# A change to a kernel

A Trainium2 kernel in raw Bass. Each change is traced through the code before it is run; then its result is given, and at the end why.

## The inputs

From the reference program:

~~~python
kernel_name = 'mk_seq_postln_d2_jaxref_r8_7e7147'
~~~

The reference program's inputs, by name, type and shape:

~~~text
L0_attn_x: float32 [4, 1024, 128]
L0_attn_w_qkv: float32 [128, 384]
L0_attn_w_out: float32 [128, 128]
L0_ffn_w1_w: float32 [512, 128]
L0_ffn_w1_s: float32 [512]
L0_ffn_w2_w: float32 [512, 128]
L0_ffn_w2_s: float32 [512]
L0_ffn_h1_w: float32 [512, 512]
L0_ffn_h1_s: float32 [512]
L0_ffn_h2_w: float32 [512, 512]
L0_ffn_h2_s: float32 [512]
L0_ffn_w3_w: float32 [128, 512]
L0_ffn_w3_s: float32 [128]
L1_attn_Wq: float32 [1024, 128]
L1_attn_Wk: float32 [256, 128]
L1_attn_Wv: float32 [256, 128]
L1_attn_Wo: float32 [128, 1024]
L1_ffn_W_gate: float32 [128, 8]
L1_ffn_W_in: float32 [8, 128, 512]
L1_ffn_b_in: float32 [8, 512]
L1_ffn_W_out: float32 [8, 512, 128]
L1_ffn_b_out: float32 [8, 128]
~~~

## The kernel

This version passes the check below. Parts that the changes do not touch are left out, as marked.

~~~python
from contextlib import ExitStack
import numpy as np
import concourse.bass as bass
from concourse import mybir
F32 = mybir.dt.float32
BF16 = mybir.dt.bfloat16
U32 = mybir.dt.uint32
ALU = mybir.AluOpType
ACT = mybir.ActivationFunctionType
AX = mybir.AxisListType
P = 128
B, T, C = 4, 1024, 128
NT = B * T
# ... lines 14 to 16 left out
NU = B * (H0 // HQ)
# ... lines 18 to 44 left out
GROUPS = exp_plan()
NG = len(GROUPS)
# ... lines 47 to 51 left out
FIRST_STEP = [GROUP_OF.index(g) for g in range(NG)]
# ... lines 53 to 58 left out
EARLY = 3
PER_GROUP = [HALF_ITEM - EARLY, 3, 2, 2, 2, 2, 3]
assert HALF_GROUP <= CHAIN_SLOT < NG - 1 and sum(PER_GROUP) + EARLY == NI - 1
def max_work(g, first, before_last, last):
# ... lines 63 to 66 left out
    at = EARLY + sum(PER_GROUP[:g])
# ... lines 68 to 71 left out
LATE = ["wo0", "w1", "w2", "h12", "w3", "s1", "s2", "sh1", "sh2", "s3", "wq", "wk", "wv", "wo1", "wo1s",
        "mask1", "qdec", "kdec", "bdec", "wgate", "b_in", "iota",
        "before", "token", "region", "upto", "multiples", "number"]
ARENA = 40128
NEAR = 36960
NE, TOPK = 8, 2
REGION = NT + P
# ... lines 79 to 85 stand in the diff
        def sb(name, shape, dt=F32):
            return ctx.enter_context(nc.sbuf_tensor(name, shape, dt))
        def sem(name):
            return ctx.enter_context(nc.semaphore(name))
        banks = ctx.enter_context(nc.psum_tensor("banks", [P, 8, 512], F32))
        q_parts = nc.dram_tensor("q_parts", [NU, HQ, PARTS * D0, T], BF16, kind="Internal").ap()
        k_parts = nc.dram_tensor("k_parts", [NU, HQ, PARTS * D0, T], BF16, kind="Internal").ap()
        rows = nc.dram_tensor("rows", [NE * REGION + NE * P, ROW], F32, kind="Internal").ap()
        best = nc.dram_tensor("best", [TOPK * NT + 2 * NE * P, C], F32, kind="Internal").ap()
        att_t = nc.dram_tensor("att_t", [NU, HQ, D0, T], F32, kind="Internal").ap()
        att_s = nc.dram_tensor("att_s", [NU, HQ, D0, T], F32, kind="Internal").ap()
        ident = sb("ident", [P, P])
# ... lines 98 to 101 left out
        late = {n: sb(n, list(a[n].shape)) for n in LATE}
        arena = sb("arena", [P, ARENA])
        def carve(memory, size):
            at = [0]
            def view(shape, dt=F32):
                n = int(np.prod(shape[1:]))
                words = n if dt == F32 else n // 2
                v = memory[:, at[0]:at[0] + words]
                at[0] += words
                assert at[0] <= size, at
                if dt != F32:
                    v = v.bitcast(dt)
                if len(shape) > 2:
                    names = " ".join("abcd"[:len(shape) - 1])
                    v = v.rearrange(f"p ({names}) -> p {names}", **dict(zip("abcd", shape[1:])))
                return v
            return view
# ... lines 119 to 145 left out
        CST = 3
# ... lines 147 to 166 left out
        s_hold = sem("s_hold")
# ... lines 168 to 175 left out
        s_zero, s_zeroed = sem("s_zero"), sem("s_zeroed")
# ... lines 177 to 209 left out
        k_all = view([P, 2, 512])
# ... lines 211 to 225 left out
        x3 = x3_rows[:, 0, :, 0:C]
        res = view([P, B, P])
# ... lines 228 to 230 left out
        w_in = view([P, NE, 512 + C])
# ... lines 232 to 240 left out
        base = view([P, NE])
# ... lines 242 to 244 left out
        sent = view([P, TOPK * B]).bitcast(U32)
        idx8 = view([P, B, 8]).bitcast(U32)
        NITER = T // P + 2
        w_dn = late["h12"][:, :, :, :].rearrange("p i k m -> p (i k m)").rearrange("p (e m) -> p e m", e=NE)
        b_in = late["b_in"][:, :].rearrange("p (e m) -> p e m", e=NE)
# ... lines 250 to 264 stand in the diff
        def quarter(x, k):
            return x[:, 512 * k:512 * k + 512].rearrange("p (b t) -> p b t", b=B)
        parts = [(quarter(halves[k // 4], k % 4), quarter(halves[2 + k // 4], k % 4)) for k in range(T // P)]
        best_v = best[0:TOPK * NT, :].rearrange("(r b p h e) k -> r b h p e k", r=TOPK, b=B, p=P, h=2)
# ... lines 269 to 275 stand in the diff
        s_up, s_gelu = sem("s_up"), sem("s_gelu")
        s_down, s_y, s_bias = sem("s_down"), sem("s_y"), sem("s_bias")
        s_back = [sem(f"s_back{k}") for k in range(XG)]
        s_parts = [sem(f"s_parts{k}") for k in range(T // P)]
        s_d = sem("s_d")
        s_rstd4, s_norm = sem("s_rstd4"), sem("s_norm")
        s_out = sem("s_result")
# ... lines 283 to 286 left out
        s_line = {n: sem(f"s_{n}") for n in lines}
        s_off = sem("s_off")
        class Tape:
            def __init__(self, eng, me, it, live, before):
                self.eng, self.me, self.it, self.live, self.before = eng, me, it, live, before
                self.count = {n: 0 for n in lines}
                self.where = {}
                self.seen = {}
                self.null = 0
# ... lines 296 to 301 stand in the diff
                    if self.before is None:
                        return
                    line, k = self.before.where[name]
                    k -= self.before.count[line]
                else:
                    line, k = self.where[name]
                if self.seen.get(line, -10 ** 6) >= k:
                    return
                self.seen[line] = k
                unit = 1 if line in ("pe", "act", "dve", "pool") else 16
                per = self.before.count[line] if self.before else 0
                value = ((self.it - 2 * (line == "scat")) * per + k) * unit
                if isinstance(value, int) and value <= 0:
                    return
                self.eng.wait_ge(s_line[line], value)
                if self.me == "sp":
                    self.eng.sem_inc(s_hold, 1)
            def flush(self):
                if self.null:
                    per = self.before.count[self.me]
                    done = self.it * per + self.count[self.me] - self.null
                    if done > 0:
                        self.eng.wait_ge(s_line[self.me], done)
                    self.eng.sem_inc(s_line[self.me], self.null)
                    self.null = 0
            def do(self, who, name, needs, fn, line=None, apart=False):
                line = line or who
                unit = 1 if line == who else 16
                if self.me == who and self.eng is not None:
                    if self.part in self.live:
                        self.flush()
                        for n in needs:
                            self.wait(n)
                        if apart:
                            if who == "dve":
                                nc.vector.memset(spare, 0.0)
                            else:
                                self.eng.sem_inc(s_hold, 1)
                        fn().then_inc(s_line[line], unit)
                    elif line == who:
                        self.count[line] += 1
                        self.null += 1
                        self.where[name] = (line, self.count[line])
                        return
                    elif line != "scat":
# ... lines 347 to 353 stand in the diff
                elif self.before is None:
                    need = []
                else:
                    need = [(name, 1) for name in self.before.users[k % 8].values()]
# ... lines 358 to 363 stand in the diff
                self.held.append(self.held[len(self.held) - 8])
            def pad_banks(self):
                while len(self.held) % 8:
                    self.skip_bank()
        def mms(pairs):
            for n, (dst, l, r) in enumerate(pairs):
                ins = nc.tensor.matmul(dst, l, r, start=(n == 0), stop=(n == len(pairs) - 1), skip_group_check=True)
            return ins
        def last(gen):
# ... lines 373 to 379 stand in the diff
                nc.vector.bn_aggr(mv[:, t, :], stats[:, t, 0:6]) for t in range(B)), apart=True)
            tp.do("dve", f"var{tag}", [f"aggr{tag}"], lambda: nc.vector.tensor_scalar(
# ... lines 382 to 387 stand in the diff
        def turned(tp, tag, src, dst, dst_free, ago=0, halves=False):
            k, bk, fr = tp.bank()
            tp.do("pe", f"turn{tag}", [(f"norm{tag}", ago)] + fr, lambda: last(
                nc.tensor.transpose(bk[:, t * P:(t + 1) * P], src[:, t, :], ident[:, :]) for t in range(B)))
            tp.do("act", f"turned{tag}", [f"turn{tag}"] + dst_free, lambda: nc.scalar.copy(
                dst.rearrange("p b t -> p (b t)") if not halves else
                dst.rearrange("p n (i t) -> p (n i) t", i=2).rearrange("p (s b) t -> p s b t", b=B),
                bk if not halves else bk.rearrange("p (b s t) -> p s b t", b=B, s=2)))
            tp.free(k, f"turned{tag}")
# ... lines 397 to 402 stand in the diff
            tp.do("sp", "sum_in", [("weighed", 1)], lambda: nc.sync.dma_start(
                sum_c, sum_v[:, :, bass.ds(it * P, P)]), line="attc")
            tp.part = "front"
            tp.do("act", "x1_copy", [("turn1", 1), ("res2", 1)], lambda: nc.scalar.copy(x1, x_in))
# ... lines 407 to 618 left out
            scale_v(3)
            attend(2)
            attend(3)
            for new, old in (("scores_last", "scores3"), ("vdec_last", "vdec31"), ("qdec_last", "qdec31"),
# ... lines 623 to 628 stand in the diff
                att_c, att_c, sum_c, ALU.mult))
            tp.part = "front"
            tile2(0)
            tp.part = "rear"
            project1(1)
# ... lines 634 to 640 stand in the diff
            tp.part = "pre"
            k, bk, fr = tp.bank()
            tp.do("pe", "outproj", ["weighed"] + fr, lambda: last(
                nc.tensor.matmul(bk[:, t * P:(t + 1) * P], att_c[:, t, :], late["wo0"][:, :], start=True, stop=True)
# ... lines 645 to 676 left out
            def route():
# ... lines 678 to 696 left out
                tp.do("dve", "next_token", [("token", 1)], lambda: nc.vector.tensor_scalar(
                    late["token"][:, :], late["token"][:, :], float(P), None, ALU.add))
                tp.do("dve", "token", ["next_token"], lambda: nc.vector.tensor_copy(
                    x3_rows[:, :, :, C].bitcast(U32), late["token"][:, :].rearrange("p (r b) -> p r b", r=TOPK)))
                tp.do("dve", "weight", ["second"], lambda: nc.vector.tensor_copy(x3_rows[:, :, :, C + 1], wgt))
# ... lines 702 to 712 stand in the diff
            k, bk, fr = tp.bank()
            tp.do("pe", "down0", ["gelu2_3"] + fr, lambda: last(mms(
                [(bk[:, t * P:(t + 1) * P], hid[0][:, kk, t * P:(t + 1) * P], late["w3"][:, kk, :])
                 for kk in range(4)]) for t in range(B)))
# ... lines 717 to 728 left out
        def prepare(me):
# ... lines 730 to 733 left out
            if me == "dve":
                nc.vector.tensor_copy(below, late["before"][:, :]).then_inc(s_init, 1)
                nc.vector.tensor_copy(base, late["region"][:, :]).then_inc(s_init, 1)
            if me == "sp":
                nc.sync.dma_start(w_in[:, :, 0:512], a["w_in"].rearrange("e p m -> p e m")).then_inc(s_experts, 16)
                nc.sync.dma_start(w_in[:, :, 512:512 + C], a["b_dn"]).then_inc(s_experts, 16)
        def rear(e, me):
            left = {"pe": [(s_pv, NG * NU), (s_out0, 4), (s_cst, CST + 1)],
# ... lines 742 to 747 left out
            e.sem_inc(s_off, 1)
            if me == "sp":
                for g in range(NE):
                    e.dma_start(rows[NE * REGION + g * P:NE * REGION + (g + 1) * P, :],
                                a["padding"][(NE + g) * P:(NE + g + 1) * P, :]).then_inc(s_pad, 16)
                e.wait_ge(s_ta, QC * NU)
                for h in range(HQ):
                    for to, at in ((att_t, 32 * h), (att_s, 32 * h + D0)):
                        e.dma_start(to[NU - 1, h, :, 512:T], ta[at:at + D0, 1, :]).then_inc(s_att_end, 16)
# ... lines 757 to 764 stand in the diff
            run(1, {"pre", "front"})
            e.wait_ge(s_init, 15)
            for s, v in [(s_att_end, 1)] + [(s_att[q], NU - q) for q in range(QC)]:
                e.wait_ge(s, 16 * 2 * HQ * v)
            with e.Fori(2, NITER - 2) as it:
                run(it, {"pre", "front", "rear"})
            run(NITER - 2, {"front", "rear"})
# ... lines 772 to 886 stand in the diff
                    e.wait_ge(s_back[k], 16 * NJ)
            for c in range(NC):
                one, two = parts[c]
                if me in ("sp", "act"):
                    r = 0 if me == "sp" else 1
                    e.dma_start((one, two)[r], best_v[r, c // 2, c % 2]).then_inc(s_parts[c], 16)
                if me == "dve":
                    e.wait_ge(s_parts[c], 32)
                    nc.vector.tensor_tensor(one, one, two, ALU.add).then_inc(s_d, 1)
# ... lines 896 to 904 left out
                    nc.vector.tensor_scalar(var_e[:, c, :], mv_e[:, c, :, 1], EPS, None, ALU.add).then_inc(s_d, 1)
# ... lines 906 to 914 left out
            for c in range(NC):
                one, two = parts[c]
                if me == "act":
                    e.wait_ge(s_rstd4, 3 * c + 3)
                    for t in range(4):
                        ins = nc.scalar.activation(two[:, t, :], one[:, t, :], ACT.Identity,
                                                   bias=less_e[:, c, t:t + 1], scale=rstd_e[:, c, t:t + 1])
                    ins.then_inc(s_norm, 1)
                if me == "sp":
                    e.wait_ge(s_norm, c + 1)
# ... lines 925 to 930 stand in the diff
                ins.then_inc(s_tab, 1)
                n[0] += 1
# ... lines 933 to 960 stand in the diff
            def tokens(n):
                e.dma_start(xT[:, n, :], a["xT"][:, n * 512:(n + 1) * 512]).then_inc(s_xT[n], 16)
            for n in range(2):
                tokens(n)
            for dst, src in ((ident[:, :], a["ident"]), (pe_[:, 0, 0:P], a["mask_qk"]), (pe_[:, 1, 0:P], a["mask_kq"])):
                e.dma_start(dst, src).then_inc(s_w, 16)
# ... lines 967 to 977 left out
            def stacks(u, p, half):
                cols = slice(512 * half, 512 * half + 512)
                n = PARTS * D0
                for r in range(PARTS):
                    turn = r * D0
# ... lines 983 to 1006 left out
            for n in LATE:
                e.dma_start(late[n][:], a[n]).then_inc(s_late, 16)
# ... lines 1009 to 1036 left out
            def clear(part):
                e.wait_ge(s_zero, 1)
                n = (NZERO - NT // 512) // 2
                for k in range(NT // 512 + n * part, NT // 512 + n * part + n):
                    e.dma_start(best[512 * k:512 * k + 512, :].rearrange("(p e) k -> p e k", p=P), att_c)\
                        .then_inc(s_zeroed, 16)
            def first_in(b, s_in, done):
                e.wait_ge(s_att[0], 16 * 2 * HQ * done)
                e.wait_ge(s_zeroed, 16 * (NZERO - NT // 512))
# ... lines 1046 to 1051 left out
        def _(e):
# ... lines 1053 to 1074 left out
            def columns4(dst, lhs, rhs, start, stop):
                for c in range(0, P, 32):
                    ins = nc.tensor.matmul(dst[c:c + 32, :], lhs[:, c:c + 32], rhs, start=start, stop=stop,
                                           skip_group_check=True)
                return ins
            def item(u, p, k, i=None):
# ... lines 1081 to 1089 left out
                for at, h in enumerate(hs):
                    col = at * n if len(hs) == 4 else at * 512
                    dst = pair[k % 2].rearrange("p a c -> p (a c)")[:, col:col + n]
# ... lines 1093 to 1098 left out
            def turn_max(u):
# ... lines 1100 to 1102 left out
                dst = pair[k % 2].rearrange("p a c -> p (a c)").bitcast(BF16)
# ... lines 1104 to 1116 left out
            def times_v(u, p, g):
                qc, steps = GROUPS[g]
# ... lines 1119 to 1124 left out
                else:
                    e.wait_ge(s_exp, NS * u + FIRST_STEP[g] + len(steps))
                pieces = sorted(((h, i, pc) for i, st in enumerate(steps) for pc in [st] for h in {x[0] for x in st}))
                done = []
                for rank in range(2):
                    for h in range(HQ):
                        mine = [(FIRST_STEP[g] + i, x) for i, st in enumerate(steps) for x in st if x[0] == h]
                        if rank < len(mine):
                            s, (_, kt, q0, n, at) = mine[rank]
                            lo = q0 - 512 * qc
                            last = g + 1 == NG or GROUPS[g + 1][0] != qc
                            done.append(nc.tensor.matmul(
                                pv_bank[32 * h:32 * h + 32, lo:lo + n], va[p][:, kt, h, :],
                                pe_[:, s % NSLOT, at:at + n], start=(g in (0, 3)), stop=last,
                                skip_group_check=True))
                done[-1].then_inc(s_pv, 1)
            first_o, first_x = (pair[i][:, 0, :].rearrange("p (b t) -> p b t", b=B) for i in range(2))
            def first_product(bs):
# ... lines 1143 to 1146 left out
                for b in bs:
                    ins = nc.tensor.matmul(first_o[:, b, :], att_c[:, b, :], late["wo0"][:, :], start=True, stop=True,
                                           skip_group_check=True)
# ... lines 1150 to 1163 left out
            def unit(u, p, first, last, i):
                for g in range(NG):
                    if g == 0:
                        e.wait_ge(s_mrow, 16 * HQ * (u + 1))
                    steps = range(FIRST_STEP[g], FIRST_STEP[g] + len(GROUPS[g][1]))
                    items = max_work(g, first, isinstance(u, int) and u == NU - 2, last)
                    def next_item():
                        ahead, k = items.pop(0)
# ... lines 1172 to 1194 left out
        def _(e):
# ... lines 1196 to 1244 left out
        def _(e):
# ... lines 1246 to 1248 left out
            for dst, src in ((identb, ident[:, :]), (mask_qk, pe_[:, 0, 0:P]), (mask_kq, pe_[:, 1, 0:P])):
                nc.vector.tensor_copy(dst[:, :], src).then_inc(s_cst, 1)
            def remainder(n):
                for w in range(2):
# ... lines 1253 to 1259 left out
                    nc.vector.tensor_tensor(rest[n % 2][:, w, :], proj_bank(n, w), qk3[n % 2][w][:, 0, :],
                                            ALU.subtract).then_inc(s_r1, 1)
# ... lines 1262 to 1270 left out
            def top(u, k):
                qt, hs, k0, n = ITEMS[k]
                e.wait_ge(s_it, NI * u + k + 1)
                src = pair[k % 2].rearrange("p a c -> p (a c)")
                if len(hs) == 4:
                    src = src[:, 0:4 * n].rearrange("p (h c) -> p h c", c=n)
                else:
                    src = pair[k % 2][:, :, 0:n]
                nc.vector.tensor_reduce(mx[:, 1 if k0 else 0, qt, hs[0]:hs[-1] + 1], src, AX.X, ALU.max)\
                    .then_inc(s_itc, 1)
            def chain(u):
# ... lines 1282 to 1286 left out
                nc.vector.tensor_scalar(m3[:, :, :, 0], mm, -1.0, None, ALU.mult).then_inc(s_m, 1)
                e.wait_ge(s_m, 5 * u + 2)
                nc.vector.scalar_tensor_tensor(out=mr, in0=mm, scalar=-1.0, in1=m3[:, :, :, 0],
                                               op0=ALU.mult, op1=ALU.subtract).then_inc(s_m, 1)
# ... lines 1291 to 1293 left out
                nc.vector.tensor_tensor(m3[:, :, :, 2], mr, m3[:, :, :, 1], ALU.subtract).then_inc(s_m3, 1)
                e.sem_inc(s_m, 1)
            def rows(u):
# ... lines 1297 to 1300 left out
                src = pair[k % 2].rearrange("p a c -> p (a c)").bitcast(BF16)
# ... lines 1302 to 1321 left out
            nc.vector.tensor_tensor(late["w3"][:, :, :], late["w3"][:, :, :],
                                    late["s3"][:, :].rearrange("p (o c) -> p o c", o=1).to_broadcast([P, 4, C]),
                                    ALU.mult).then_inc(s_cst, 1)
            def first_norm(lo, hi, s_in, n):
# ... lines 1326 to 1329 left out
                nc.vector.tensor_tensor(att_c[:, bs, :], att_c[:, bs, :], sum_c[:, bs, :], ALU.mult).then_inc(s_ln0, 1)
                e.wait_ge(s_out0, 1 if lo == 0 else 3)
                nc.vector.tensor_tensor(x_in[:, bs, :], pair[0][:, 0, lo * P:hi * P].rearrange("p (b c) -> p b c", c=P),
                                        x_in[:, bs, :], ALU.add).then_inc(s_ln0, 1)
# ... lines 1334 to 1342 left out
                nc.vector.tensor_scalar(var[:, bs], mv[:, bs, 1], EPS, None, ALU.add).then_inc(s_ln0, 1)
# ... lines 1344 to 1352 left out
        def _(e):
# ... lines 1354 to 1381 left out
            for n in range(2, NCH):
                for w in range(2):
                    e.wait_ge(s_q2, 2 * n + w + 1)
                    nc.gpsimd.tensor_tensor(qk3[n % 2][w][:, 2, :], rest[n % 2][:, w, :], qk3[n % 2][w][:, 1, :],
                                            ALU.subtract).then_inc(s_q4, 1)
# ... lines 1387 to 1389 left out
            def triangle(u, g):
                steps = GROUPS[g][1]
                first_slot = FIRST_STEP[g] % NSLOT
                places = sorted({x[4] for x in steps[0] if x[1] * P == x[2]})
                e.wait_ge(s_exp, NS * u + FIRST_STEP[g] + len(steps))
                e.sem_inc(s_hold, 1)
# ... lines 1396 to 1421 left out
def layouts(x):
# ... lines 1423 to 1433 left out
    order = np.array([[4 * (2 * kp + g) + i for g in range(2)] for kp in range(2) for i in range(4)])
# ... lines 1435 to 1460 left out
    p = np.arange(P)
    a["before"] = (p[:, None] < p[None, :]).astype(f32)
    group = np.arange(TOPK * B)
    a["token"] = ((group // B) * NT + (group % B) * T - P + p[:, None]).astype(f32)
# ... lines 1465 to 1471 stand in the diff
    a["iota"] = np.broadcast_to(np.arange(8, dtype=f32), (P, 8))
    eye = np.eye(P, dtype=np.float32)
    a["ident"] = eye
    upper = np.where(np.arange(P)[:, None] >= np.arange(P)[None, :], 0.0, NEG)
# ... lines 1476 to 1489 left out
~~~

## The check

Each version is built for the chip and then run in the instruction-level simulator with its race detector on. The run must end, and the outputs must be finite and agree with the reference within bounds. A version can fail by a data race, a semaphore race, a deadlock, NaN or inf, wrong values, a read of memory that it has not written, or a refusal by the build. The simulator fills memory that was never written with NaN and refuses most reads of bytes that still belong to an earlier tile.

## Change 1, to the kernel above

~~~diff
--- before.py
+++ after.py
@@ -79,7 +79,10 @@
 NTILE = TOPK * NT // P + NE
 NZERO = (TOPK * NT + 2 * NE * P) // 512
 ROW = C + 2
-XG = 8
+XG = 12
+AHEAD = 24
+LATER = NTILE - AHEAD
+assert AHEAD % XG == 0 and P * AHEAD + NE * (P - 1) <= TOPK * B * P * (T // P - 2)
 assert NTILE % XG == 0
 def program(nc, a, out):
     with ExitStack() as ctx:
@@ -250,15 +253,22 @@
         bias = gated[:, 0, 0:2 * C].rearrange("p (n c) -> p n c", n=2)
         reuse = carve(q_all.rearrange("p a b -> p (a b)"), 8 * 512)
         x_g, y_g = reuse([P, XG, ROW]), reuse([P, XG, C])
-        x_gT, h_g = reuse([P, 4, P]), reuse([P, 2, 512])
+        x_gT, h_g = reuse([P, 4, P]), k_all
         mv_e, st_e = reuse([P, T // P, B, 2]), reuse([P, T // P, B, 8])
         var_e, rstd_e, less_e = (reuse([P, T // P, B]) for _ in range(3))
         reuse = carve(rot_ab, 4096)
-        table = reuse([P, 2 * NTILE + NE]).bitcast(U32)
-        t_count, t_tiles, t_cum = (reuse([P, NE]) for _ in range(3))
-        t_cmp, t_sq, t_ge = reuse([P, NE, T * B // P]), reuse([P, NE, NE]), reuse([P, NTILE, NE])
-        t_expert, t_skip, t_row = (reuse([P, NTILE]) for _ in range(3))
-        STEPS_TAB = 16
+        table = reuse([P, 2 * LATER + NE]).bitcast(U32)
+        t_count, t_tiles, t_cum, t_delta = (reuse([P, NE]) for _ in range(4))
+        t_start = reuse([P, NE + 1])
+        t_cmp, t_sq, t_ge = reuse([P, NE, T * B // P]), reuse([P, NE, NE]), reuse([P, LATER, NE])
+        t_expert, t_skip, t_row = (reuse([P, LATER]) for _ in range(3))
+        STEPS_TAB = 21
+        reuse = carve(arena[:, NEAR:NEAR + 1024], 1024)
+        plan = reuse([P, 2 * AHEAD]).bitcast(U32)
+        p_count, p_full, p_cum, p_taken, p_rest = (reuse([P, NE]) for _ in range(5))
+        p_cmp, p_sq, p_ge = reuse([P, NE, T * B // P]), reuse([P, NE, NE]), reuse([P, AHEAD, NE])
+        p_expert, p_skip, p_row = (reuse([P, AHEAD]) for _ in range(3))
+        STEPS_PLAN = 19
         w_now = hid_both[:, 0:4 * (512 + C)].rearrange("p (k m) -> p k m", k=4)
         halves = [q_dec.rearrange("p a i b t -> p (a i b t)"), state.rearrange("p b i d -> p (b i d)"),
                   sm.rearrange("p a t -> p (a t)"), o_t.rearrange("p b i t -> p (b i t)")]
@@ -269,7 +279,7 @@
         plain_v = best[0:NT, :].rearrange("(b c p) k -> c p b k", b=B, p=P)
         s_experts = sem("s_experts")
         s_pad = sem("s_pad")
-        s_tab = sem("s_tab")
+        s_tab, s_plan = sem("s_tab"), sem("s_plan")
         s_xg = [sem(f"s_xg{k}") for k in range(XG)]
         s_w1 = sem("s_w1")
         s_tp, s_xt = sem("s_tp"), sem("s_xt")
@@ -296,6 +306,8 @@
                 self.held = []
                 self.users = [{} for _ in range(8)]
                 self.part = None
+                self.tiles = None
+                self.two = None
             def wait(self, need):
                 name, ago = (need, 0) if isinstance(need, str) else need
                 if ago:
@@ -347,7 +359,19 @@
                         self.eng.sem_inc(s_line[line], 16)
                 self.count[line] += 1
                 self.where[name] = (line, self.count[line])
+            def narrow(self):
+                last = {}
+                for k in range(len(self.held)):
+                    last[k % 8] = self.held[k]
+                self.two = [last[6], last[7]]
+                self.turn = 0
+                return [n for b in range(6) for n in last[b]]
             def bank(self):
+                if self.two is not None:
+                    if self.part not in self.live:
+                        return None, banks[:, 6, :], []
+                    self.turn ^= 1
+                    return -1 - self.turn, banks[:, 6 + self.turn, :], self.two[self.turn]
                 k = len(self.held)
                 if k >= 8:
                     need = self.held[k - 8]
@@ -358,6 +382,11 @@
                 self.held.append(need)
                 return k, banks[:, k % 8, :], need
             def free(self, k, name):
+                if k is None:
+                    return
+                if k < 0:
+                    self.two[-1 - k] = [name]
+                    return
                 self.held[k] = [name] if self.part in self.live else self.held[k] + [name]
                 self.users[k % 8][self.part] = name
             def skip_bank(self):
@@ -373,7 +402,7 @@
             for ins in gen:
                 pass
             return ins
-        def layernorm(tp, tag, need, src, dst, dst_free):
+        def layernorm(tp, tag, need, src, dst, dst_free, mid=None):
             tp.do("dve", f"stats{tag}", [need], lambda: last(
                 nc.vector.bn_stats(stats[:, t, 0:6], src[:, t, :]) for t in range(B)))
             tp.do("dve", f"aggr{tag}", [f"stats{tag}"], lambda: last(
@@ -382,6 +411,8 @@
                 var[:, :], mv[:, :, 1], EPS, None, ALU.add))
             tp.do("pool", f"rstd{tag}", [f"var{tag}"], lambda: nc.gpsimd.tensor_tensor(
                 rstd[:, :], var[:, :], minus_half[:, :], ALU.pow))
+            if mid:
+                mid()
             tp.do("dve", f"norm{tag}", [f"rstd{tag}"] + dst_free, lambda: last(
                 nc.vector.tensor_scalar(dst[:, t, :], src[:, t, :], mv[:, t, 0:1], rstd[:, t:t + 1],
                                         ALU.subtract, ALU.mult) for t in range(B)))
@@ -397,6 +428,9 @@
         def body(tp):
             it = tp.it
             c = it - 2
+            def slot(j, *who):
+                if tp.tiles:
+                    tp.tiles.slot(j, who)
             tp.part = "pre"
             tp.do("sp", "att_in", [("outproj", 1)], lambda: nc.sync.dma_start(
                 att_c, att_v[:, :, bass.ds(it * P, P)]), line="attc")
@@ -623,6 +657,8 @@
                              ("attn_last", "pv3"), ("grow_last", "grow3"), ("kt_last", "kt1")):
                 tp.where[new] = tp.where[old]
             project1(0)
+            if tp.tiles:
+                tp.tiles.begin(tp)
             tp.part = "pre"
             tp.do("dve", "inverse", ["sum_in"], lambda: nc.vector.reciprocal(sum_c, sum_c))
             tp.do("dve", "weighed", ["inverse", "att_in"], lambda: nc.vector.tensor_tensor(
@@ -634,7 +670,15 @@
             tp.part = "front"
             tile2(1)
             tp.part = "rear"
-            layernorm(tp, 3, "res3_1", res, x3, [("scatter7", 1), ("stored", 1)])
+            if tp.tiles:
+                tp.tiles.first_up()
+            layernorm(tp, 3, "res3_1", res, x3, [("scatter7", 1), ("stored", 1)], lambda: slot(0, "sp", "pe", "act", "dve"))
+            slot(0, "y", "pool")
+            slot(1, "sp", "pe", "act", "dve")
+            if tp.me == "dve" and tp.eng is not None and isinstance(it, int) and it == NITER - 2:
+                tp.wait(("base", 1))
+                tp.wait(("outproj", 1))
+                plan_table()
             tp.do("act", "x3_again", ["norm3", ("scatter7", 1)], lambda: nc.scalar.copy(x3_rows[:, 1, :, 0:C], x3))
             tp.do("act", "stored", ["norm3"], lambda: nc.scalar.dma_start(
                 plain_v[bass.ds(c, 1)].rearrange("c p b k -> p (c b) k"), x3), line="out")
@@ -702,11 +746,15 @@
             tp.part = "front"
             tile2(2)
             tp.part = "rear"
+            slot(1, "y", "pool")
+            slot(2, "act")
             turned(tp, 3, x3, x3T, [("gate", 1), "up_b3"])
             tp.part = "front"
             tile2(3)
             tp.part = "rear"
+            slot(2, "sp", "pe", "dve", "y", "pool")
             choose()
+            slot(3, "sp", "pe", "act", "dve", "y", "pool")
             tp.part = "pre"
             turned(tp, 1, x_in, x1T, ["gate", "up_b3"])
             tp.part = "front"
@@ -757,8 +805,9 @@
             e.wait_ge(s_off, 5)
             dry = Tape(None, me, 0, {"pre", "front", "rear"}, None)
             body(dry)
-            def run(it, live):
+            def run(it, live, tiles=None):
                 tp = Tape(e, me, it, live, dry)
+                tp.tiles = tiles
                 body(tp)
                 tp.flush()
             run(0, set())
@@ -772,115 +821,159 @@
             if me == "sp":
                 e.wait_ge(s_line["pe"], (NITER - 2) * dry.count["pe"] + dry.where["hid2_3"][1])
                 e.dma_start(w_dn, a["w_dn"].rearrange("e p m c -> p e (m c)")).then_inc(s_experts, 16)
-            run(NITER - 1, {"rear"})
-            experts(e, me)
-        def experts(e, me):
-            if me == "dve":
-                tile_table()
-            if me in ("sp", "act"):
-                e.wait_ge(s_tab, 1)
-                for g in range(NE):
-                    if g % 2 == (me == "act"):
-                        r = e.value_load(table[0:1, 2 * NTILE + g:2 * NTILE + g + 1], min_val=0,
+            tiles = Tiles(e, me)
+            run(NITER - 1, {"rear"}, tiles)
+            experts(e, me, tiles)
+        class Tiles:
+            def __init__(self, e, me):
+                self.e, self.me = e, me
+                self.chain, self.fns = self.steps()
+            def steps(self):
+                e, me = self.e, self.me
+                def at(j, row):
+                    if isinstance(j, int) and j < AHEAD:
+                        return plan[0:1, AHEAD * row + j:AHEAD * row + j + 1]
+                    if isinstance(j, int) and j == AHEAD:
+                        e.wait_ge(s_tab, STEPS_TAB)
+                    if isinstance(j, int):
+                        return table[0:1, LATER * row + j - AHEAD:LATER * row + j - AHEAD + 1]
+                    return table[0:1, bass.ds(LATER * row - AHEAD + j, 1)]
+                def expert_of(j):
+                    return e.value_load(at(j, 0), min_val=0, max_val=NE - 1)
+                def wait(s, v):
+                    if not isinstance(v, int) or v > 0:
+                        e.wait_ge(s, v)
+                def load(J, k):
+                    if isinstance(J, int) and XG * J + k == AHEAD:
+                        e.wait_ge(s_line["scat"], 16 * TOPK * B * (NITER - 2))
+                        e.wait_ge(s_pad, 16 * 2 * NE)
+                    r = e.value_load(at(XG * J + k, 1), min_val=0, max_val=NE * REGION + NE * P - P)
+                    wait(s_back[k], 16 * J)
+                    e.dma_start(x_g[:, k, :], rows[bass.ds(r, P), :]).then_inc(s_xg[k], 16)
+                def turn(J, k):
+                    e.wait_ge(s_xg[k], 16 * (J + 1))
+                    wait(s_xt, XG * J + k - 1)
+                    nc.tensor.transpose(banks[:, k % 2, 0:P], x_g[:, k, 0:C], ident[:, :]).then_inc(s_tp, 1)
+                def up(J, k):
+                    e.wait_ge(s_xt, XG * J + k + 1)
+                    e.wait_ge(s_w1, XG * J + k + 1)
+                    wait(s_gelu, XG * J + k - 1)
+                    for m in range(4):
+                        ins = nc.tensor.matmul(banks[:, 2 + k % 2, m * P:(m + 1) * P],
+                                               w_now[:, k % 4, m * P:(m + 1) * P],
+                                               x_gT[:, k % 4, :], start=True, stop=True, skip_group_check=True)
+                    ins.then_inc(s_up, 1)
+                def down(J, k):
+                    x = expert_of(XG * J + k)
+                    e.wait_ge(s_gelu, XG * J + k + 1)
+                    wait(s_y, XG * J + k - 1)
+                    mms([(banks[:, 4 + k % 2, 0:P], h_g[:, k % 2, m * P:(m + 1) * P],
+                          w_dn[:, bass.ds(x, 1), m * P:(m + 1) * P].rearrange("p o m -> p (o m)"))
+                         for m in range(4)]).then_inc(s_down, 1)
+                def gelu(J, k):
+                    x = expert_of(XG * J + k)
+                    e.wait_ge(s_up, XG * J + k + 1)
+                    wait(s_down, XG * J + k - 1)
+                    for m in range(4):
+                        ins = nc.scalar.activation(h_g[:, k % 2, m * P:(m + 1) * P], banks[:, 2 + k % 2, m * P:(m + 1) * P],
+                                                   ACT.Gelu, bias=b_in[:, bass.ds(x, 1), m])
+                    ins.then_inc(s_gelu, 1)
+                def take_x(J, k):
+                    e.wait_ge(s_tp, XG * J + k + 1)
+                    wait(s_up, XG * J + k - 3)
+                    nc.vector.tensor_copy(x_gT[:, k % 4, :], banks[:, k % 2, 0:P]).then_inc(s_xt, 1)
+                def take_w(J, k):
+                    x = expert_of(XG * J + k)
+                    wait(s_up, XG * J + k - 3)
+                    wait(s_bias, XG * J + k - 3)
+                    nc.vector.tensor_copy(w_now[:, k % 4, :], w_in[:, bass.ds(x, 1), :].rearrange("p o m -> p (o m)"))\
+                        .then_inc(s_w1, 1)
+                def take_y(J, k):
+                    e.wait_ge(s_down, XG * J + k + 1)
+                    e.wait_ge(s_bias, XG * J + k + 1)
+                    wait(s_back[k], 16 * J)
+                    nc.vector.scalar_tensor_tensor(out=y_g[:, k, :], in0=banks[:, 4 + k % 2, 0:P],
+                                                   scalar=x_g[:, k, C + 1:C + 2], in1=bias[:, k % 2, :],
+                                                   op0=ALU.mult, op1=ALU.add).then_inc(s_y, 1)
+                def weigh(J, k):
+                    e.wait_ge(s_xg[k], 16 * (J + 1))
+                    e.wait_ge(s_w1, XG * J + k + 1)
+                    wait(s_y, XG * J + k - 1)
+                    nc.vector.tensor_scalar(bias[:, k % 2, :], w_now[:, k % 4, 512:512 + C], x_g[:, k, C + 1:C + 2], None, ALU.mult).then_inc(s_bias, 1)
+                def back(J, k):
+                    if isinstance(J, int) and XG * J + k == 0:
+                        e.wait_ge(s_zeroed, 16 * (NZERO - NT // 512))
+                        e.wait_ge(s_line["out"], 16 * NITER)
+                    e.wait_ge(s_y, XG * J + k + 1)
+                    e.sem_inc(s_hold, 1)
+                    nc.gpsimd.indirect_dma_start(
+                        out=best, out_offset=bass.IndirectOffsetOnAxis(x_g[:, k, C:C + 1].bitcast(U32), 0),
+                        in_=y_g[:, k, :], in_offset=None, compute_op=ALU.add).then_inc(s_back[k], 16)
+                chain = {"sp": [(load, XG)], "pe": [(turn, 3), (up, 1), (down, 0)], "act": [(gelu, 0)],
+                         "dve": [(take_x, 3), (take_w, 2), (weigh, 1), (take_y, 0)], "pool": [(back, 0)]}[me]
+                return chain, dict(load=load, turn=turn, up=up, down=down, gelu=gelu, take_x=take_x, take_w=take_w,
+                                   weigh=weigh, take_y=take_y, back=back)
+            def do(self, name, j):
+                self.fns[name](*divmod(j, XG))
+            def begin(self, tp):
+                e, me = self.e, self.me
+                owed = tp.narrow()
+                if me in ("sp", "act", "dve"):
+                    tp.wait("scores3")
+                    tp.wait("qdec31")
+                if me in ("sp", "pe", "act", "dve"):
+                    e.wait_ge(s_plan, STEPS_PLAN)
+                if me in ("pe", "dve"):
+                    e.wait_ge(s_experts, 48)
+                if me == "sp":
+                    e.wait_ge(s_line["scat"], 16 * TOPK * B * (NITER - 4))
+                    for j in range(XG):
+                        self.do("load", j)
+                if me == "pe":
+                    for n in owed:
+                        tp.wait(n)
+                    for j in range(3):
+                        self.do("turn", j)
+                if me == "dve":
+                    tp.wait(("mul3", 1))
+                    for name, m in (("take_x", 3), ("take_w", 2), ("weigh", 1)):
+                        for j in range(m):
+                            self.do(name, j)
+            def first_up(self):
+                if self.me == "pe":
+                    self.do("up", 0)
+            def slot(self, j, who):
+                me = self.me
+                if me not in who and not (me == "dve" and "y" in who):
+                    return
+                for fn, ahead in self.chain:
+                    last = me == "dve" and ahead == 0
+                    if ("y" in who if last else me in who):
+                        fn(*divmod(j + ahead, XG))
+        def experts(e, me, tiles):
+            table_parts = tile_table() if me == "dve" else iter(())
+            for j in range(4, AHEAD):
+                tiles.slot(j, ("sp", "pe", "act", "dve", "y", "pool"))
+                if j in (5, 7, 9):
+                    next(table_parts, None)
+                if me == "sp" and j in (6, 7, 8, 9):
+                    if j == 6:
+                        e.wait_ge(s_tab, 1)
+                    for g in range(2 * j - 12, 2 * j - 10):
+                        r = e.value_load(table[0:1, 2 * LATER + g:2 * LATER + g + 1], min_val=0,
                                          max_val=NE * REGION - P)
                         e.dma_start(rows[bass.ds(r, P), :], a["padding"][g * P:(g + 1) * P, :]).then_inc(s_pad, 16)
-            if me in ("sp", "dve"):
-                e.wait_ge(s_tab, STEPS_TAB)
-            if me == "sp":
-                e.wait_ge(s_pad, 16 * 2 * NE)
-            left = {"sp": [(s_line["scat"], 16 * TOPK * B * (NITER - 2))], "act": [(s_line["out"], 16 * NITER)]}
-            for s, v in left.get(me, []):
-                e.wait_ge(s, v)
-            e.sem_inc(s_off, 1)
-            e.wait_ge(s_off, 10)
-            if me in ("pe", "act"):
-                e.wait_ge(s_tab, STEPS_TAB)
-            if me in ("pe", "dve"):
-                e.wait_ge(s_experts, 48)
-            def at(j):
-                return table[0:1, j:j + 1] if isinstance(j, int) else table[0:1, bass.ds(j, 1)]
-            def expert_of(j):
-                return e.value_load(at(j), min_val=0, max_val=NE - 1)
-            def wait(s, v):
-                if not isinstance(v, int) or v > 0:
-                    e.wait_ge(s, v)
-            def load(J, k):
-                r = e.value_load(at(NTILE + XG * J + k), min_val=0, max_val=NE * REGION + NE * P - P)
-                wait(s_back[k], 16 * J)
-                e.dma_start(x_g[:, k, :], rows[bass.ds(r, P), :]).then_inc(s_xg[k], 16)
-            def turn(J, k):
-                e.wait_ge(s_xg[k], 16 * (J + 1))
-                wait(s_xt, XG * J + k - 1)
-                nc.tensor.transpose(banks[:, k % 2, 0:P], x_g[:, k, 0:C], ident[:, :]).then_inc(s_tp, 1)
-            def up(J, k):
-                e.wait_ge(s_xt, XG * J + k + 1)
-                e.wait_ge(s_w1, XG * J + k + 1)
-                wait(s_gelu, XG * J + k - 1)
-                for m in range(4):
-                    ins = nc.tensor.matmul(banks[:, 2 + k % 2, m * P:(m + 1) * P],
-                                           w_now[:, k % 4, m * P:(m + 1) * P],
-                                           x_gT[:, k % 4, :], start=True, stop=True, skip_group_check=True)
-                ins.then_inc(s_up, 1)
-            def down(J, k):
-                x = expert_of(XG * J + k)
-                e.wait_ge(s_gelu, XG * J + k + 1)
-                wait(s_y, XG * J + k - 1)
-                mms([(banks[:, 4 + k % 2, 0:P], h_g[:, k % 2, m * P:(m + 1) * P],
-                      w_dn[:, bass.ds(x, 1), m * P:(m + 1) * P].rearrange("p o m -> p (o m)"))
-                     for m in range(4)]).then_inc(s_down, 1)
-            def gelu(J, k):
-                x = expert_of(XG * J + k)
-                e.wait_ge(s_up, XG * J + k + 1)
-                wait(s_down, XG * J + k - 1)
-                for m in range(4):
-                    ins = nc.scalar.activation(h_g[:, k % 2, m * P:(m + 1) * P], banks[:, 2 + k % 2, m * P:(m + 1) * P],
-                                               ACT.Gelu, bias=b_in[:, bass.ds(x, 1), m])
-                ins.then_inc(s_gelu, 1)
-            def take_x(J, k):
-                e.wait_ge(s_tp, XG * J + k + 1)
-                wait(s_up, XG * J + k - 3)
-                nc.vector.tensor_copy(x_gT[:, k % 4, :], banks[:, k % 2, 0:P]).then_inc(s_xt, 1)
-            def take_w(J, k):
-                x = expert_of(XG * J + k)
-                wait(s_up, XG * J + k - 3)
-                wait(s_bias, XG * J + k - 3)
-                nc.vector.tensor_copy(w_now[:, k % 4, :], w_in[:, bass.ds(x, 1), :].rearrange("p o m -> p (o m)"))\
-                    .then_inc(s_w1, 1)
-            def take_y(J, k):
-                e.wait_ge(s_down, XG * J + k + 1)
-                e.wait_ge(s_bias, XG * J + k + 1)
-                wait(s_back[k], 16 * J)
-                nc.vector.scalar_tensor_tensor(out=y_g[:, k, :], in0=banks[:, 4 + k % 2, 0:P],
-                                               scalar=x_g[:, k, C + 1:C + 2], in1=bias[:, k % 2, :],
-                                               op0=ALU.mult, op1=ALU.add).then_inc(s_y, 1)
-            def weigh(J, k):
-                e.wait_ge(s_xg[k], 16 * (J + 1))
-                e.wait_ge(s_w1, XG * J + k + 1)
-                wait(s_y, XG * J + k - 1)
-                nc.vector.tensor_scalar(bias[:, k % 2, :], w_now[:, k % 4, 512:512 + C], x_g[:, k, C + 1:C + 2], None, ALU.mult).then_inc(s_bias, 1)
-            def back(J, k):
-                e.wait_ge(s_y, XG * J + k + 1)
-                e.sem_inc(s_hold, 1)
-                nc.gpsimd.indirect_dma_start(
-                    out=best, out_offset=bass.IndirectOffsetOnAxis(x_g[:, k, C:C + 1].bitcast(U32), 0),
-                    in_=y_g[:, k, :], in_offset=None, compute_op=ALU.add).then_inc(s_back[k], 16)
-            chain = {"sp": [(load, 0)], "pe": [(turn, 3), (up, 1), (down, 0)], "act": [(gelu, 0)],
-                     "dve": [(take_x, 3), (take_w, 2), (weigh, 1), (take_y, 0)], "pool": [(back, 0)]}[me]
             NJ = NTILE // XG
-            for fn, ahead in chain:
-                for k in range(ahead):
-                    fn(0, k)
-            def tiles(J, final):
+            def group(J, final):
                 for k in range(XG):
-                    for fn, ahead in chain:
+                    for fn, ahead in tiles.chain:
                         if k + ahead < XG:
                             fn(J, k + ahead)
                         elif not final:
                             fn(J + 1, k + ahead - XG)
-            tiles(0, False)
-            with e.Fori(1, NJ - 1) as J:
-                tiles(J, False)
-            tiles(NJ - 1, True)
+            with e.Fori(AHEAD // XG, NJ - 1) as J:
+                group(J, False)
+            group(NJ - 1, True)
             NC = 2 * B
             if me in ("sp", "act"):
                 for k in range(XG):
@@ -925,6 +1018,39 @@
                     e.dma_start(out_v[c // 2, c % 2], two).then_inc(s_out, 16)
             if me == "sp":
                 e.wait_ge(s_out, 16 * NC)
+        def wide(x, m):
+            return x.rearrange("p (o e) -> p o e", o=1).to_broadcast([P, m, x.shape[1]])
+        def deep(x, m):
+            return x.rearrange("p (e o) -> p e o", o=1).to_broadcast([P, x.shape[1], m])
+        def plan_table():
+            n = [0]
+            def step(ins):
+                ins.then_inc(s_plan, 1)
+                n[0] += 1
+                if n[0] < STEPS_PLAN:
+                    nc.vector.wait_ge(s_plan, n[0])
+            v = nc.vector
+            step(v.tensor_tensor(p_count, base, late["region"][:, :], ALU.subtract))
+            step(v.tensor_scalar(p_count, p_count, 1.0 - P, None, ALU.add))
+            step(v.tensor_tensor(p_cmp, deep(p_count, T * B // P), wide(late["multiples"], NE), ALU.is_gt))
+            step(v.tensor_reduce(p_full, p_cmp, AX.X, ALU.add))
+            step(v.tensor_tensor(p_sq, late["upto"][:, :, :], wide(p_full, NE), ALU.mult))
+            step(v.tensor_reduce(p_cum, p_sq, AX.X, ALU.add))
+            step(v.tensor_tensor(p_ge, wide(p_cum, AHEAD), deep(late["number"][:, 0:AHEAD], NE), ALU.is_le))
+            step(v.tensor_reduce(p_expert, p_ge, AX.X, ALU.add))
+            step(v.tensor_tensor(p_ge, p_ge, wide(p_full, AHEAD), ALU.mult))
+            step(v.tensor_reduce(p_skip, p_ge, AX.X, ALU.add))
+            step(v.tensor_tensor(p_skip, late["number"][:, 0:AHEAD], p_skip, ALU.subtract))
+            step(v.tensor_scalar(p_skip, p_skip, float(P), None, ALU.mult))
+            step(v.scalar_tensor_tensor(out=p_row, in0=p_expert, scalar=float(REGION), in1=p_skip,
+                                        op0=ALU.mult, op1=ALU.add))
+            step(v.tensor_copy(plan[:, 0:AHEAD], p_expert))
+            step(v.tensor_copy(plan[:, AHEAD:2 * AHEAD], p_row))
+            step(v.tensor_scalar(p_taken, p_cum, float(AHEAD), None, ALU.min))
+            step(v.tensor_tensor(p_rest, p_cum, p_full, ALU.subtract))
+            step(v.tensor_scalar(p_rest, p_rest, float(AHEAD), None, ALU.min))
+            step(v.tensor_tensor(p_taken, p_taken, p_rest, ALU.subtract))
+            assert n[0] == STEPS_PLAN
         def tile_table():
             n = [0]
             def step(ins):
@@ -933,28 +1059,34 @@
                 if n[0] < STEPS_TAB:
                     nc.vector.wait_ge(s_tab, n[0])
             v = nc.vector
-            def wide(x, m):
-                return x.rearrange("p (o e) -> p o e", o=1).to_broadcast([P, m, x.shape[1]])
-            def deep(x, m):
-                return x.rearrange("p (e o) -> p e o", o=1).to_broadcast([P, x.shape[1], m])
-            step(v.tensor_copy(table[:, 2 * NTILE:2 * NTILE + NE], base))
+            step(v.tensor_copy(table[:, 2 * LATER:2 * LATER + NE], base))
             step(v.tensor_tensor(t_count, base, late["region"][:, :], ALU.subtract))
             step(v.tensor_tensor(t_cmp, deep(t_count, T * B // P), wide(late["multiples"], NE), ALU.is_gt))
             step(v.tensor_reduce(t_tiles, t_cmp, AX.X, ALU.add))
+            step(v.tensor_tensor(t_tiles, t_tiles, p_taken, ALU.subtract))
             step(v.tensor_tensor(t_sq, late["upto"][:, :, :], wide(t_tiles, NE), ALU.mult))
             step(v.tensor_reduce(t_cum, t_sq, AX.X, ALU.add))
-            step(v.tensor_tensor(t_ge, wide(t_cum, NTILE), deep(late["number"], NE), ALU.is_le))
+            yield
+            step(v.tensor_tensor(t_ge, wide(t_cum, LATER), deep(late["number"], NE), ALU.is_le))
             step(v.tensor_reduce(t_expert, t_ge, AX.X, ALU.add))
-            step(v.tensor_tensor(t_ge, t_ge, wide(t_tiles, NTILE), ALU.mult))
+            step(v.tensor_tensor(t_count, t_cum, t_tiles, ALU.subtract))
+            step(v.tensor_tensor(t_count, p_taken, t_count, ALU.subtract))
+            step(v.scalar_tensor_tensor(out=t_start[:, 0:NE], in0=t_count, scalar=float(P), in1=late["region"][:, :],
+                                        op0=ALU.mult, op1=ALU.add))
+            step(v.tensor_scalar(t_start[:, NE:NE + 1], t_cum[:, NE - 1:NE], -float(P), float(NE * REGION),
+                                 ALU.mult, ALU.add))
+            step(v.tensor_tensor(t_delta, t_start[:, 1:NE + 1], t_start[:, 0:NE], ALU.subtract))
+            yield
+            step(v.tensor_tensor(t_ge, t_ge, wide(t_delta, LATER), ALU.mult))
             step(v.tensor_reduce(t_skip, t_ge, AX.X, ALU.add))
-            step(v.tensor_tensor(t_skip, late["number"][:, :], t_skip, ALU.subtract))
-            step(v.tensor_scalar(t_skip, t_skip, float(P), None, ALU.mult))
-            step(v.scalar_tensor_tensor(out=t_row, in0=t_expert, scalar=float(REGION), in1=t_skip,
+            step(v.scalar_tensor_tensor(out=t_row, in0=late["number"][:, :], scalar=float(P), in1=t_skip,
                                         op0=ALU.mult, op1=ALU.add))
+            step(v.tensor_scalar(t_row, t_row, t_start[:, 0:1], None, ALU.add))
             step(v.tensor_scalar(t_expert, t_expert, float(NE - 1), None, ALU.min))
-            step(v.tensor_copy(table[:, 0:NTILE], t_expert))
-            step(v.tensor_copy(table[:, NTILE:2 * NTILE], t_row))
+            step(v.tensor_copy(table[:, 0:LATER], t_expert))
+            step(v.tensor_copy(table[:, LATER:2 * LATER], t_row))
             assert n[0] == STEPS_TAB
+            yield
         @block.sync
         def _(e):
             e.dma_start(wqkv[:, :], a["w_qkv"]).then_inc(s_wq, 16)
@@ -1465,7 +1597,7 @@
     a["region"] = np.broadcast_to(REGION * np.arange(NE, dtype=f32), (P, NE))
     a["upto"] = np.broadcast_to(np.tril(np.ones((NE, NE), f32)), (P, NE, NE))
     a["multiples"] = np.broadcast_to(P * np.arange(NT // P, dtype=f32), (P, NT // P))
-    a["number"] = np.broadcast_to(np.arange(NTILE, dtype=f32), (P, NTILE))
+    a["number"] = np.broadcast_to(np.arange(LATER, dtype=f32), (P, LATER))
     padding = np.zeros((2 * NE * P, ROW), np.uint32)
     padding[:, C] = TOPK * NT + np.arange(2 * NE * P)
     a["padding"] = padding.view(f32)
~~~

### Trace

1. Hunks in order.
 - Constants: XG 8→12, AHEAD=24, LATER=48.
 - Carves: `x_g`, `y_g`, `x_gT` in `q_all`; `h_g` moves to `k_all`; the table goes in `rot_ab`; a new `plan` sits at `arena[NEAR:NEAR+1024]`.
 - New semaphore `s_plan`; `s_xg` and `s_back` grow to 12 each.
 - Tape: `narrow`, and `bank`/`free` over banks 6 and 7.
 - `layernorm` gains `mid`. `body` gains `slot`, `begin`, `first_up` and a `plan_table` call.
 - `experts` becomes class `Tiles`; the `s_off` 10 barrier goes; SP alone writes the padding.
 - `plan_table` has 19 steps and `tile_table` 21 in three parts; `number` shrinks to 48.

2. Sizes. NTILE = 64+8 = 72, and 72%12 = 0. The assert gives 3072+1016 = 4088 ≤ 6144. `q_all`: 1560+1536+512+64+256+96 = 4024 ≤ 4096 words. `rot_ab`: 104+32+9+256+64+384+144 = 993. Plan: 48+40+256+64+192+72 = 672 ≤ 1024. `h_g` needs [P,2,512], which is `k_all`'s shape. Nine semaphores are added; the total cannot be formed from the printed lines.

3. Plan arithmetic. At it=8, `tp.wait(("base",1))` gives the base after it=2..7, six chunks, 6144 rows. `p_count + 1 - P > 128m` holds exactly when count ≥ 128(m+1), so it counts full tiles. There are at least (6144-1016)/128 > 40 of them, so j<24 always finds an expert ≤ 7. `p_row` is expert*4224 + 128*(j - skipped), inside full rows. The printed steps number 19. Each waits for the one before, which the Trainium skill's VectorE page demands of a same-engine read after write.

4. Could the plan overwrite something live? The second wait is `("outproj",1)`, whose operand is `att_c`. In it=8 the live parts are front and rear, so `att_in`, `sum_in` and `weighed` (all pre) do not run. What lies at NEAR is in left-out lines; 1024 words and this wait fit `att_c` plus `sum_c`.

5. Table arithmetic. Ceiling tiles minus `p_taken` sum to between 40 and 48. `t_start[e]` is region_e + 128*(taken - prior). The deltas telescope, so row j is t_start[expert] + 128j. Past the end, row = NE*REGION + 128*(j - total), at most +896, equal to the load's bound. The steps are 7+7+7 = 21, matching the constant.

6. Are rows ready for early loads? SP waits `16*TOPK*B*(NITER-4)` = 768, the 48 scatters of it=2..7. Could it=8 scatters supply those increments early? In it=8 `norm3` waits `("scatter7",1)`, value (6*8)*16 = 768, and the data its scatters send comes from `norm3`. So the first 48 have landed before the 49th. Later scatters and padding write rows at or past the planned base, so full tiles are disjoint. Load 24 waits scat 1024 and `s_pad` 256, both the full totals.

7. Who orders table reads? `at` waits on `s_tab` only for an integer j equal to 24. SP meets it at slot 12, DVE in `take_w(24)` at slot 22. PE's `down(24)` and ACT's `gelu(24)` run with register J and have no such wait. For PE, `turn(24)` in slot 21 waits `s_xg[0]` ≥ 48, and that load was issued by SP after `s_tab` ≥ 21. For ACT, `gelu(23)` waits `s_up` ≥ 24; PE emits `up(23)` in slot 22, after `turn(24)`. Both reads are ordered by a chain.

8. Loop edges. SP: `begin` loads 0..11, slots 0..23 load 12..35, Fori J=2..4 loads groups 3..5, the final group none: 72. PE reaches turn 26, up 24, down 23 before Fori, which continues at 27, 25, 24. Register index LATER*row - 24 + j starts at 0 and ends within 96. Rotations k%4 and k%2 stay consistent since 12 divides by 4.

9. Deadlock among slots? Pool's `back(0)` waits `out` ≥ 160, so it=9 `stored` must land. On ACT `stored` follows `gelu(0)`, `gelu(1)`. `gelu(1)` needs `up(1)`, which needs `s_xt` ≥ 2 and `s_w1` ≥ 2, both given in DVE's `begin`. `norm3` sits after DVE slot 0 without `take_y`: `take_x(3)` needs `turn(3)`, `weigh(1)` needs s_y ≥ 0. `rstd3` precedes `back(0)` on Pool. No cycle. SP blocks in load 12 until `back(0)`, but no printed live SP work in that iteration follows. At slot 2, `gelu(2)` needs `up(2)` from PE slot 1, and `down(2)` follows it; `weigh(3)` needs s_y ≥ 2, from slot 1's `y`. Clear.

10. Could PE's `owed` waits include names of dead parts whose null increments are still pending? `free` keeps such names. ACT and DVE flush at their next live `do`. Before `begin` stand `scale_v(3)`, `attend(2)`, `attend(3)`, `project1(0)` in rear; their bodies are left out, so this cannot be settled line by line, though live work lies between. `turned3`'s "up_b3" is flushed before PE's live `turn3`.

11. Banks. Tiles use 0..5. `narrow` returns the last users of 0..5, which PE waits on before `turn(0)`; later live rear work alternates 6 and 7, each with its own last-user list. Dead parts get `None` and are ignored by `free`. The PSUM collision rule of the Trainium skill is met on these lines.

12. Overlays without the `s_off` barrier. SP, ACT and DVE wait `scores3` and `qdec31` before touching `q_all`/`k_all`. `w_now` overlays hid: its it=8 PE readers, `down0` among them, precede `scores3` of it=9 on PE, and matmuls complete in program order. `bias` over `gated` adds the wait on `("mul3",1)`. `h_g` is written only after `up(0)`, so behind all earlier PE work. `w_dn` and `w_in` are covered by `s_experts` ≥ 48.

13. Padding. SP waits `s_tab` ≥ 1, DVE's first part at j=5; pairs g=0..7 go at j=6..9. With the eight earlier writes this makes 16*16 = 256. `best` adds follow `s_zeroed` and `out`, now waited for on Pool itself; final reads wait `s_back` ≥ 96.

14. Weighing. No printed line fails. The riskiest access is the early load of `rows` beside running scatters, closed by the 768 wait and the full-tile count. Next is PE's unguarded table read, closed through `s_xg`. Left-out lines (NEAR's layout, null flushes, semaphore total) keep some doubt. The forecast is a pass.

Verdict before the run: it passes the check (chance of passing: 72 in 100).

### Result

The version passed the check. It also gave the right result on a Trainium2 chip.

## Why change 1 passed

A near version failed with a data race:

~~~text
RaceCondition: Single-core race (core 0)
READ(best) without proper synchronization with prior op WRITE(best) that updates s_out to 160, but this READ only waited on s_out >= 144. Both are SDMA packets (numbered per (queue, engine) ring, over the whole run, in the order their producers registered them): prior is packets on HWDGE queue of Activation (qActDynamicHW) engines 0,1,2,3,4,5,6,7,8,9,10,11,12,13,14,15 (#7 on engine 0); current is packet #112 on SWDGE queue 0 (qPoolDynamic) engine 8: different DMA queues, and nothing but a waited semaphore orders packets across queues. Remedy: wait the earlier DMA's semaphore before issuing the [cut]
[cut]
~~~

From that version to this one:

~~~diff
--- before.py
+++ after.py
@@ -904,6 +904,4 @@
                     if isinstance(J, int) and XG * J + k == 0:
                         e.wait_ge(s_zeroed, 16 * (NZERO - NT // 512))
-                        e.wait_ge(s_line["out"], 16 * (NITER - 2))
-                    if isinstance(J, int) and XG * J + k == AHEAD:
                         e.wait_ge(s_line["out"], 16 * NITER)
                     e.wait_ge(s_y, XG * J + k + 1)
~~~

The riskiest place is the accumulate into `best`. `plain_v` is `best[0:NT]`, so the plain store `stored`, issued from Activation, and Pool's `indirect_dma_start` with `compute_op=ALU.add` address one DRAM tensor. The deciding rule is the DMA skill page's: an accumulating DMA reads its destination and writes it later, so the completion semaphore of an earlier DMA on the same bytes must be waited first. The message asks for that wait between these two accesses of `best`.

NITER is 10, so `e.wait_ge(s_line["out"], 16 * NITER)` waits for 160, the last `stored`, before tile 0.

The near version waited for 128 at tile 0; its wait for 160 stood under a test for an integer J at tile 24, but Pool's `back(24)` runs in the Fori with register J and so has no such wait. Its message names an Activation write that brings `s_out` to 160 and a Pool-queue read sure only of 144. The 144 likely came through `norm3`, which waits `("stored",1)`: 9*16 at it=9, before `take_y` lets Pool go. Only the store of it=9 stayed unordered, and the moved wait orders it.

By the printed plan the first 24 tiles hold tokens of chunks 0 to 5, while that store writes chunk 7. For those 24 tiles the bytes are thus likely disjoint; for later tiles this does not hold. Harm to the near version on a chip was not run.

The wait adds no cycle: `stored` needs `norm3`, which precedes `take_y(0)` on DVE and needs no scatter-add.

The trace in hindsight. The forecast was right. Steps 9 and 13 decided it: Pool's `back(0)` waits `out` for 160 and forms no cycle. Step 14 ranked the `rows` loads and the table read as riskiest and passed over `best`, the tensor the near run failed on. Recounted: 4024, 993 and 672 words, 19 and 21 steps, 768, 1024 and 256, 72 loads. Step 4's "fit `att_c` plus `sum_c`" is a guess about left-out lines; step 10 and step 12's use of `mul3` also rest on such lines. The pass settles those doubts and the semaphore total for the checked run, and the chip gave the right result.

To carry over. When accumulating DMAs are moved ahead of a removed barrier, list every plain store into the same DRAM tensor and check that the issuing queue waits for the last store's full count before the first accumulate.
